# A change to a kernel

A Trainium2 kernel in raw Bass. Each change is traced through the code before it is run; then its result is given, and at the end why.

## The inputs

From the reference program:

~~~python
kernel_name = 'mk_xattn_ffn_d1_seqx_r4_61b588'
~~~

The reference program's inputs, by name, type and shape:

~~~text
x: float32 [4, 1024, 256]
ctx_1024: float32 [4, 77, 256]
fside_Bx16_0: float32 [4, 16]
L0_xattn_ln1_w: float32 [256]
L0_xattn_ln1_b: float32 [256]
L0_xattn_ln2_w: float32 [256]
L0_xattn_ln2_b: float32 [256]
L0_xattn_Wq: float32 [256, 1024]
L0_xattn_Wkv: float32 [256, 2048]
L0_xattn_Wout: float32 [1024, 256]
L0_ffn_Wr: float32 [256, 9]
L0_ffn_Wg: float32 [9, 256, 704]
L0_ffn_Wu: float32 [9, 256, 704]
L0_ffn_Wd: float32 [9, 704, 256]
~~~

## The kernel

This version passes the check below. Parts that the changes do not touch are left out, as marked.

~~~python
import math
from contextlib import ExitStack
import concourse.bass as bass
from concourse import mybir
F32 = mybir.dt.float32
F32R = mybir.dt.float32r
F16 = mybir.dt.float16
I32 = mybir.dt.int32
U32 = mybir.dt.uint32
ALU = mybir.AluOpType
ACT = mybir.ActivationFunctionType
AX_X = mybir.AxisListType.X
P = 128
B, S, D = 4, 1024, 256
M, H, DH = 77, 16, 64
INNER = H * DH
E, FI = 9, 704
KT = D // P
T = B * S // P
# ... lines 20 to 27 left out
BM = B * M
# ... lines 29 to 47 left out
PT_GROUPS = [(c, min(c + 4, KC)) for c in range(0, KC, 4)]
NG = len(PT_GROUPS)
W = 256
WB = W // P
REGION = B * S + W
MAX_TILES = B * S // W
EARLY = 3
EARLY_ROWS = EARLY * W
EARLY_SEEN = 27
NP = 2 * B * S // W - EARLY
NS = 8
SINGLES_AFTER = (2, 5, 9, 12, 16, 19, 23, 26)
SEGS = 2 * E
# ... lines 61 to 65 left out
FC = (FI + P - 1) // P
FHALF = FI - (FC - 1) * P
FULL = (FC - 1) * P
UNITS = FC // 2
# ... lines 70 to 73 left out
assert FHALF * 2 == P and len(PIECES) == 2 * UNITS
UNIT_COLS = [[(2 * u * P, min(2 * u + 2, FC) * P), (FI + FHALF + 2 * u * P, min(FI + FHALF + (2 * u + 2) * P, GU))] for u in range(UNITS)]
WEIGHT_SLOTS = 3
NOTES = 3
TILES = [(WB, n - EARLY) for n in range(EARLY)]
for pair in range(NP):
# ... lines 80 to 82 left out
NT = len(TILES)
TILE_UNITS = [UNITS if blocks > 1 else 2 for blocks, _ in TILES]
UNITS_TO = [sum(TILE_UNITS[:t]) for t in range(NT + 1)]
SILUS_TO = [sum(UNITS if blocks > 1 else 1 for blocks, _ in TILES[:t]) for t in range(NT + 1)]
BLOCKS_TO = [sum(blocks for blocks, _ in TILES[:t]) for t in range(NT + 1)]
def is_pair(t):
    return TILES[t][0] > 1
def half_of(t):
    return 0 if t < EARLY else t % 2
def gate_pieces_to(t):
    return (t - EARLY) * 2 * KT
def down_pieces_to(t):
    return (t - EARLY) * (len(PIECES) - 2 * KT)
def program(nc, x, ctx_rows, fside, ln1_w, ln1_b, ln2_w, ln2_b, wq, wkv, wout, wr, wg, wu, wd, wout_turned, out):
    valmat_dram = nc.dram_tensor("valmat_dram", (B, H, M, DE), F32).ap()
    expert_in = nc.dram_tensor("expert_in", (ROWS, ROW), F32).ap()
    with ExitStack() as ctx:
        def sem(name):
            return ctx.enter_context(nc.semaphore(name))
        def sb(name, shape, dt=F32, on=ctx):
            return on.enter_context(nc.sbuf_tensor(name, shape, dt))
        banks = ctx.enter_context(nc.psum_tensor("banks", [P, 8, 512], F32))
        bank = [banks[:, i, :] for i in range(8)]
        late = ExitStack()
# ... lines 107 to 111 left out
        late.close()
# ... lines 113 to 122 left out
        before = sb("before", [P, P], F16)
        ones_h = sb("ones_h", [P, P], F16)
        blank = sb("blank", [P, WB, ROW])
        tile_steps = sb("tile_steps", [P, MAX_TILES])
        half_steps = sb("half_steps", [P, MAX_TILES])
# ... lines 128 to 133 left out
        tile_ids = sb("tile_ids", [P, NP])
# ... lines 135 to 139 left out
        tile_table = sb("tile_table", [P, 3, NP], I32)
        single_table = sb("single_table", [P, 2, NS], I32)
        tail_row = sb("tail_row", [P, E], I32)
# ... lines 143 to 148 stand in the diff
        gate_den = [sb(f"gate_den{i}", [P, 1]) for i in range(2)]
        top_slot = [sb(f"top_slot{i}", [P, 2], I32) for i in range(4)]
        rows_on = ExitStack()
# ... lines 152 to 171 left out
        att = ExitStack()
# ... lines 173 to 180 left out
        prep = ExitStack()
# ... lines 182 to 188 left out
        prep.close()
        keymat = [sb(f"keymat_{n}", [P, B, KT * HKE], F32R, att) for n in ("hi", "lo")]
        prep = ExitStack()
        wq_head = sb("wq_head", [P, PAIRS, 2, D], F32, prep)
        k_head = sb("k_head", [P, PAIRS, 2, BM], F32, prep)
        early = ExitStack()
# ... lines 195 to 199 left out
        side_row = sb("side_row", [1, B * H], F32, early)
# ... lines 201 to 203 left out
        side = sb("side", [P, B, H], F32, early)
        side_scale = sb("side_scale", [P, B, H], F32, early)
        side_shift = sb("side_shift", [P, B, H], F32, early)
        early.close()
        val_st = [sb(f"val_st{i}", [P, STORE_HEADS, DE], F32, prep) for i in range(STORE_BUFFERS)]
        prep.close()
        prob = [sb(f"prob{i}", [P, HK], F32, att) for i in range(2)]
        prob_t = [[sb(f"prob_t{i}_{n}", [P, KC, P], F32R, att) for n in ("hi", "lo")] for i in range(2)]
        whole = ExitStack()
        late_f = sb("late_f", [P, 2, KC, DE], F32, whole)
        whole.close()
        valmat_hi = sb("valmat_hi", [P, 2, KC, DE], F32R, att)
        whole = ExitStack()
        valmat_f = sb("valmat_f", [P, 2, KC, DE], F32, whole)
        whole.close()
        valmat_lo = sb("valmat_lo", [P, 2, KC, DE], F32R, att)
        late_st = [x[:, 1, i:i + STORE_HEADS, :] for x in (late_f, valmat_f) for i in (0, STORE_HEADS)]
        att.close()
        ffn = ExitStack()
# ... lines 223 to 229 left out
               [sb("hid1_hi", [P, FC, W], F32R, ffn), hid1_lo]]
        res = [sb("res0", [P, WB, D], F32, ffn), res1]
        tok_gate = sb("tok_gate", [P, NOTES, WB], F32, ffn)
# ... lines 233 to 266 stand in the diff
        def gate_up_of(w):
            return w[:, 0:GUCOLS].rearrange("p (k f) -> p k f", k=KT)
        def down_of(w):
# ... lines 270 to 353 left out
        scattered = [sem(f"scattered{i}") for i in range(4)]
# ... lines 355 to 360 left out
        sums_stored = sem("sums_stored")
        last_stored = sem("last_stored")
# ... lines 363 to 373 left out
        fresh_ready = sem("fresh_ready")
# ... lines 375 to 393 left out
        pads_zeroed = sem("pads_zeroed")
# ... lines 395 to 399 left out
        PREP_V = 0
# ... lines 401 to 447 left out
        def has(s, lag):
            return 0 <= s - lag < T
# ... lines 450 to 464 left out
        def _(sp):
# ... lines 466 to 522 left out
            sp.dma_start(out[B * S:, :].rearrange("(a p) d -> p a d", p=P), blank[:, :, 0:D]).then_inc(sums_stored, 16)
# ... lines 524 to 572 left out
            sp.wait_ge(sums_stored, 16 * B)
            load_gate_up(most_expert, spare_wgt[:], early_gu_loaded)
            sp.wait_ge(scores_done, T * len(SCORE_BANKS))
            for i in range(4):
                sp.wait_ge(scattered[i], 32 * len(range(i, EARLY_SEEN, 4)))
# ... lines 578 to 593 left out
            for i in range(4):
                sp.wait_ge(scattered[i], 32 * (T // 4))
# ... lines 596 to 601 left out
            sp.wait_ge(fresh_ready, 1)
            load_pair_gate_up(1)
            sp.wait_ge(tok_turned, EARLY)
            sp.wait_ge(tok_noted, EARLY)
# ... lines 606 to 626 left out
            for t in range(EARLY, NT):
# ... lines 628 to 632 left out
                if t == EARLY + 1:
                    sp.wait_ge(singles_ready, 1)
                    sp.wait_ge(early_split, UNITS)
# ... lines 636 to 640 left out
            sp.wait_ge(added, BLOCKS_TO[NT] * 16)
        @block.gpsimd
        def _(pool):
# ... lines 644 to 733 left out
            def scatter(t, c):
                pool.wait_ge(rows_made, t * 3 + 3)
                pool.sem_inc(scatters_begun, 1)
                pool.wait_ge(slot_ready, t + 1)
                pool.sem_inc(scatters_begun, 1)
                for k in range(2):
                    nc.gpsimd.indirect_dma_start(
                        expert_in, bass.IndirectOffsetOnAxis(ap=top_slot[c % 4][:, k:k + 1], axis=0),
                        xn[c % 4][:, k, :], None).then_inc(scattered[c % 4], 16)
# ... lines 743 to 761 left out
                                        ).then_inc(prob_ready, 1)
            def step(s, c):
                if has(s, 3):
# ... lines 765 to 776 stand in the diff
                ahead = s // TB + 1
                if ahead < B:
                    if s % TB == STATS_DONE - 1:
                        x_variance(ahead)
                    elif s % TB == STATS_DONE:
                        x_root(ahead, 0)
                    elif s % TB == STATS_DONE + 1:
                        x_root(ahead, 1)
                    elif s % TB == STATS_DONE + 2:
# ... lines 786 to 796 left out
            scatter(T - 3, T - 3)
# ... lines 798 to 807 left out
            scatter(T - 2, T - 2)
            second_gate(T - 1, T - 1)
            scatter(T - 1, T - 1)
# ... lines 811 to 817 left out
            pool.wait_ge(sums_stored, 16 * (B + 1))
            pool.wait_ge(last_stored, 16)
            for t in range(NT):
                if t + 2 < NT:
# ... lines 822 to 825 left out
        def _(act):
# ... lines 827 to 840 left out
            for c in range(PAIRS):
                act.wait_ge(prep_made, PREP_V + c + 1)
                src = prep_bank(PREP_V + c)
                nc.scalar.activation(v_whole[:, :, c, :], src[:, 0:(CR - 1) * P].rearrange("p (r n) -> p r n", n=P), ACT.Copy)
                nc.scalar.activation(v_last[:, c, :], src[:, (CR - 1) * P:BM], ACT.Copy).then_inc(prep_moved, 1)
# ... lines 846 to 854 left out
            def round_router():
                for k in range(KT):
                    ins = nc.scalar.activation(keymat[0][:, :, k * HKE + HK:(k + 1) * HKE],
                                               wr_sb[:, k, :].unsqueeze(1).to_broadcast([P, B, EX]), ACT.Copy)
# ... lines 859 to 874 left out
            for m in range(MATS):
# ... lines 876 to 880 left out
                nc.scalar.activation(keymat[0][:, :, at:at + M], mat_bank(m)[:, 0:BM].rearrange("p (b k) -> p b k", b=B),
# ... lines 882 to 890 left out
            def softmax_exp(t, c, i):
                act.wait_ge(row_min_made, t * len(SCORE_BANKS) + i + 1)
                h0, h1 = SCORE_BANKS[i]
                for h in range(h0, h1):
                    ins = nc.scalar.activation(prob[c % 2][:, h * M:(h + 1) * M], bank[i][:, (h - h0) * M:(h - h0 + 1) * M],
                                               ACT.Exp, bias=row_min[c % 2][:, h:h + 1], scale=-1.0,
                                               accum_out=row_sum[c % 2][:, h:h + 1])
                ins.then_inc(exp_done, 1)
# ... lines 899 to 901 left out
            def prob_round(t, c, g):
                act.wait_ge(prob_turned, t * NG + (g + 1))
                c0, c1 = PT_GROUPS[g]
                for rows, m0, m1 in turned_chunks(c0, c1):
                    ins = nc.scalar.activation(prob_t[c % 2][0][0:rows, m0:m1, :],
# ... lines 907 to 918 stand in the diff
                if s % TB >= VALS_FROM and s // TB + 1 < B:
# ... lines 920 to 925 stand in the diff
                    turn_move(s, c)
                if has(s, 0):
# ... lines 928 to 936 stand in the diff
                    nc.scalar.activation(gap_exp[(c - 3) % 2][:], gap[(c - 3) % 2][:], ACT.Exp, scale=y_rstd[:]).then_inc(gap_exp_done, 1)
                if s == 1:
                    for g in range(len(VAL_CHUNKS)):
                        val_round(0, g)
                if s == T:
                    for u in range(1, UNITS):
                        early_round(u)
            def tok_move(t):
                act.wait_ge(tok_turned, t + 1)
                nc.scalar.activation(tokens_t(t, 0), turned_tokens(t), ACT.Copy).then_inc(tok_moved, 1)
            def weights_of(t):
                if not is_pair(t):
                    return spare_wgt[:]
                n = TILES[t][1]
                return loaded_weights(act.value_load(tile_table[0:1, 2, n:n + 1], min_val=0, max_val=WEIGHT_SLOTS - 1) if n else 0)
            def round_pieces(t, u, src):
                act.wait_ge(*weights_loaded(t, True))
                for p0, p1 in PIECES[2 * u:2 * u + 2]:
                    nc.scalar.activation(wgt_hi[half_of(t)][:, p0:p1], src[:, p0:p1], ACT.Copy).then_inc(weights_hi, 1)
            def round_down(t, src):
                act.wait_ge(*weights_loaded(t, False))
                if t > EARLY:
                    act.wait_ge(down_done, t - 1)
                for p0, p1 in PIECES[2 * KT:]:
                    nc.scalar.activation(wgt_hi[half_of(t)][:, p0:p1], src[:, p0:p1], ACT.Copy).then_inc(down_hi, 1)
            def early_round(u):
                if not u:
                    act.wait_ge(early_gu_loaded, WEIGHT_LOADS)
                hi, src = (gate_up_of(w) for w in (wgt_hi[0], spare_wgt))
                for c0, c1 in UNIT_COLS[u]:
                    ins = nc.scalar.activation(hi[:, :, c0:c1], src[:, :, c0:c1], ACT.Copy)
                ins.then_inc(early_hi, 1)
# ... lines 969 to 972 left out
            def silu(t, u):
                q = (UNITS_TO[t] + u) % 2
                act.wait_ge(gu_done, UNITS_TO[t] + u + 1)
                if u < UNITS - 1:
                    nc.scalar.activation(gate_act[q][:], unit_banks(t, u)[:, :, 0:W], ACT.Silu).then_inc(silu_done, 1)
                else:
                    nc.scalar.activation(gate_act[q][:, 0, :], unit_banks(t, u)[:, 0, 0:W], ACT.Silu)
                    nc.scalar.activation(gate_act[q][FHALF:P, 1, :], unit_banks(t, u)[0:FHALF, 1, 0:W], ACT.Silu).then_inc(silu_done, 1)
# ... lines 981 to 983 left out
            def hid_round(t, u):
                q, i = (UNITS_TO[t] + u) % 2, t % 2
                act.wait_ge(hid_made, UNITS_TO[t] + u + 1)
                if u < UNITS - 1:
                    nc.scalar.activation(hid[i][0][:, 2 * u:2 * u + 2, :], hid_f[q][:], ACT.Copy).then_inc(hid_hi, 1)
                else:
                    nc.scalar.activation(hid[i][0][:, FC - 2, :], hid_f[q][:, 0, :], ACT.Copy)
                    nc.scalar.activation(hid[i][0][0:FHALF, FC - 1, :], hid_f[q][0:FHALF, 1, :], ACT.Copy).then_inc(hid_hi, 1)
# ... lines 992 to 999 left out
            def res_move(t):
                i = t % 2
                act.wait_ge(tok_noted, t + 1)
                if t > 1:
                    act.wait_ge(added, BLOCKS_TO[t - 1] * 16)
                for a in range(TILES[t][0]):
# ... lines 1006 to 1011 stand in the diff
                own = weights_of(t) if t >= EARLY else None
                for u in range(UNITS):
                    silu(t, u)
                    if ahead and u < UNITS - 1:
                        round_pieces(t + 1, u, src)
                    hid_round(t, u)
                    if u == UNITS - 2:
                        if t < NT - 1:
# ... lines 1020 to 1027 stand in the diff
                src = None if last else weights_of(t + 1)
                single_silu(t)
                if not last:
                    round_pieces(t + 1, 0, src)
                    tok_move(t + 1)
                    round_pieces(t + 1, 1, src)
                if last:
                    round_down(t, spare_wgt[:])
                res_move(t - 1)
# ... lines 1037 to 1041 left out
            silu(0, 0)
            early_down_round()
            hid_round(0, 0)
            silu(0, 1)
            tok_move(1)
            hid_round(0, 1)
            silu(0, 2)
            hid_round(0, 2)
            silu(1, 0)
            hid_round(1, 0)
            silu(1, 1)
            tok_move(2)
            silu(1, 2)
# ... lines 1055 to 1065 stand in the diff
                    single_step(t)
            res_move(NT - 1)
        @block.tensor
        def _(pe):
# ... lines 1070 to 1079 left out
            nc.tensor.matmul(bank[2][:, P:P + B * H], ones[0:1, :], side_row[:], start=True, stop=True).then_inc(small_turned, 1)
# ... lines 1081 to 1165 left out
            def turn_probs(t, c, g):
                c0, c1 = PT_GROUPS[g]
                if c * NG + g >= 2:
                    pe.wait_ge(prob_split, t * NG + (g - 1))
                for m in range(c0, c1):
                    n = P if m < KC - 1 else KLAST
                    mm = nc.tensor.transpose(bank[3 + (c * NG + g) % 2][0:n, (m - c0) * P:(m - c0 + 1) * P],
                                             prob[c % 2][:, m * P:m * P + n], ident[:])
                mm.then_inc(prob_turned, 1)
            def tok_turn(t):
                i, blocks = t % 2, TILES[t][0]
                pe.wait_ge(*tokens_loaded(t))
                if t > 1:
                    pe.wait_ge(tok_split, t - 1)
                    if not is_pair(t - 2):
                        pe.wait_ge(hid_ready, UNITS_TO[t - 1])
                for k in range(KT):
                    for a in range(blocks):
                        mm = nc.tensor.transpose(turned_tokens(t)[:, k, a * P:(a + 1) * P], tok[i][:, a, k * P:(k + 1) * P], ident[:])
                mm.then_inc(tok_turned, 1)
# ... lines 1186 to 1193 left out
            def gate_up(t, u, between=None):
                i = t % 2
                pe.wait_ge(*gate_up_split(t, u))
                pe.wait_ge(tok_split, t + 1)
                unit_free(t, u)
                w = [gate_up_of(x[half_of(t)]) for x in (wgt_hi, wgt_lo)]
                for f in range(2 * u, 2 * u + 2):
                    if between is not None and f % 2:
                        between()
                    starts = [(0, f * P), (W, FI + FHALF + f * P)] if f < FC - 1 else [(0, FULL)]
                    for at, col in starts:
                        for k in range(KT):
                            mm = product(unit_banks(t, u)[:, f % 2, at:at + W], [x[:, k, col:col + P] for x in w],
                                         [x[:, k, :] for x in tok_t[i]], k == 0, k == KT - 1)
                mm.then_inc(gu_done, 1)
            def attend(t, c, g):
                pe.wait_ge(prob_split, t * NG + (g + 1))
# ... lines 1211 to 1216 left out
            def ranks(t):
                pe.wait_ge(picks_ready, t + 1)
                nc.tensor.matmul(bank[7][:, 16:16 + E], before[:], picks[:], start=True, stop=False)
                mm = nc.tensor.matmul(bank[7][:, 16:16 + E], ones_h[:], picks_sum[:], start=False, stop=True)
                if t == T - 1:
                    nc.tensor.matmul(bank[7][:, 32:32 + E], ones_h[:], picks[:], start=True, stop=False)
                    mm = nc.tensor.matmul(bank[7][:, 32:32 + E], ones_h[:], picks_sum[:], start=False, stop=True)
                mm.then_inc(ranks_done, 1)
            def step(s, c):
                if s == 2:
                    for moved in val_moved:
                        pe.wait_ge(moved, VALS // 2)
                if has(s, 2):
# ... lines 1230 to 1237 stand in the diff
                    for i in range(len(SCORE_BANKS)):
                        if i == len(SCORE_BANKS) - 1 and has(s, 2):
                            turn_probs(s - 2, c - 2, NG - 1)
                        if not s:
                            pe.wait_ge(mat_lo, keys_for(i))
                            if i == len(SCORE_BANKS) - 1:
                                pe.wait_ge(wr_cols_split, 1)
# ... lines 1245 to 1254 stand in the diff
                    if c > 2:
                        pe.wait_ge(att_added, s - 2)
                    for g in range(NG):
# ... lines 1258 to 1263 stand in the diff
                if has(s, 3) and s != T and s < T + 2:
                    ranks(s - 3)
            for s in range(T + 2):
# ... lines 1267 to 1273 stand in the diff
                pe.wait_ge(tok_split, t + 1)
                w = [gate_up_of(x) for x in (wgt_hi[i], wgt_lo[i])]
                for n in range(3):
# ... lines 1277 to 1292 left out
            def down(t):
                i, blocks = t % 2, TILES[t][0]
                pe.wait_ge(*down_split(t))
                pe.wait_ge(hid_ready, UNITS_TO[t + 1] - (t == NT - 1))
                if t > 1:
                    pe.wait_ge(res_ready, BLOCKS_TO[t - 1])
                elif t:
# ... lines 1300 to 1313 left out
                if t == NT - 1:
# ... lines 1315 to 1326 left out
            def pair_step(t):
                for u in range(UNITS):
                    gate_up(t, u)
                    if u == UNITS - 2:
                        if t < NT - 1:
                            tok_turn(t + 1)
                        down(t - 1)
            def single_step(t):
                single_gate_up(t)
                if t + 1 < NT:
                    tok_turn(t + 1)
                down(t - 1)
                hid_turn(t)
            for u in range(UNITS - 1):
                gate_up(1, u)
# ... lines 1342 to 1348 stand in the diff
                    single_step(t)
            down(NT - 1)
        @block.vector
        def _(dve):
            def settle():
                dve.drain()
# ... lines 1355 to 1367 left out
            nc.vector.tensor_copy(side[:].rearrange("p b h -> p (b h)"), bank[2][:, P:P + B * H]).then_inc(small_made, 1)
# ... lines 1369 to 1405 left out
            for c in range(PAIRS):
# ... lines 1407 to 1409 left out
                for i in range(2):
                    own = slice(i * DH, (i + 1) * DH)
                    other = slice((1 - i) * DH, (2 - i) * DH)
                    keys = bank[4 + c % 4][own, 0:BM].rearrange("p (b k) -> p b k", b=B)
                    for rows, by in ((own, side_scale), (other, side_shift)):
                        ins = nc.vector.tensor_tensor(k_head[rows, c, i, :].rearrange("p (b k) -> p b k", b=B), keys,
                                                      by[own, :, 2 * c + i].unsqueeze(2).to_broadcast([DH, B, M]), ALU.mult)
                ins.then_inc(keys_moved, 1)
            def mat_rest(m):
# ... lines 1419 to 1422 left out
                src = mat_bank(m)[:, 0:BM].rearrange("p (b k) -> p b k", b=B)
                nc.vector.tensor_tensor(lo, src, hi.bitcast(F32), ALU.subtract).then_inc(mat_lo, 1)
# ... lines 1425 to 1452 left out
            for m in range(X_OFF_AT, MATS):
                if m == X_OFF_AT:
                    dve.wait_ge(wr_cols_hi, 1)
                    for k in range(KT):
                        hi, lo = (z[:, :, k * HKE + HK:(k + 1) * HKE] for z in keymat)
                        ins = nc.vector.tensor_tensor(lo, wr_sb[:, k, :].unsqueeze(1).to_broadcast([P, B, EX]), hi.bitcast(F32),
# ... lines 1459 to 1467 left out
            def prob_rest(t, c, g):
                c0, c1 = PT_GROUPS[g]
                dve.wait_ge(prob_moved, t * NG + (g + 1))
                for rows, m0, m1 in turned_chunks(c0, c1):
                    hi, lo = (p[0:rows, m0:m1, :] for p in prob_t[c % 2])
                    ins = nc.vector.tensor_tensor(lo, turned_bank(c, g, rows, m0 - c0, m1 - c0), hi.bitcast(F32), ALU.subtract)
                ins.then_inc(prob_split, 1)
# ... lines 1475 to 1482 left out
            def normalise(t, c):
                dve.wait_ge(y_rstd_made, t + 1)
                if c >= 4:
                    dve.wait_ge(scattered[c % 4], ((t - c) // 4 + c // 4) * 32)
# ... lines 1487 to 1500 left out
            def softmax_inv(t, c):
                dve.wait_ge(exp_done, (t + 1) * len(SCORE_BANKS))
                nc.vector.reciprocal(row_inv[c % 2][:], row_sum[c % 2][:]).then_inc(inv_done, 1)
            def all_logits(t, c):
                settle()
                nc.vector.scalar_tensor_tensor(out=centre[:], in0=wr_sum[:, 0:E], scalar=y_mv[:, 0:1], in1=x_logits[c % 4][:],
                                               op0=ALU.mult, op1=ALU.subtract)
                settle()
                nc.vector.tensor_tensor(logits[:], bank[6][:, D:D + E], centre[:], ALU.subtract).then_inc(att_added, 1)
# ... lines 1510 to 1540 left out
                nc.vector.reciprocal(xn[c % 4][:, 0, GATE:GATE + 1], gate_den[c % 2][:]).then_inc(gate_made, 1)
            def step(s, c):
                if has(s, 3):
# ... lines 1544 to 1549 stand in the diff
                if has(s, 0):
                    softmax_min(s, c, 0)
# ... lines 1552 to 1563 stand in the diff
                    own_logits(s, c)
                    softmax_min(s, c, 2)
                if has(s, 3):
                    top_two(c - 3)
                if has(s, 2):
                    prob_rest(s - 2, c - 2, NG - 1)
                if s == T:
                    tok_rest(0)
                    early_rest(0)
                if has(s, -1):
# ... lines 1574 to 1579 left out
                if has(s, 3):
                    normalise(s - 3, c - 3)
                    route()
                if not s:
                    softmax_inv(s, c)
                ahead = s // TB + 1
                if ahead < B:
                    t = ahead * TB + 2 * (s % TB)
                    if s % TB < STATS_DONE and t >= X_PARTS[1][1]:
                        token_stats(t, t + 2)
# ... lines 1590 to 1595 stand in the diff
            def table_counts():
                nc.vector.scalar_tensor_tensor(out=rows_end[:], in0=most[:], scalar=-float(EARLY_ROWS), in1=next_row[:],
                                               op0=ALU.mult, op1=ALU.add)
                settle()
                nc.vector.tensor_tensor(pair_rows[:], rows_end[:], pair_start[:], ALU.subtract)
                nc.vector.tensor_tensor(count[:], rows_end[:], region_start[:], ALU.subtract)
                settle()
            def tiles_over(rows, steps, to):
                nc.vector.tensor_tensor(tile_used[:], rows[:].unsqueeze(2).to_broadcast([P, E, MAX_TILES]),
                                        steps[:].unsqueeze(1).to_broadcast([P, E, MAX_TILES]), ALU.is_gt)
                settle()
                nc.vector.tensor_reduce(to[:], tile_used[:], AX_X, ALU.add)
                settle()
            def table_tiles():
                tiles_over(pair_rows, half_steps, tiles_of)
                nc.vector.tensor_tensor_scan(tiles_upto[:], ones[:, 0:E], tiles_of[:], 0.0, ALU.mult, ALU.add)
                nc.vector.tensor_scalar(jump[:], tiles_of[:], -float(W), float(REGION), ALU.mult, ALU.add)
                settle()
            def table_experts():
                nc.vector.tensor_tensor(past[:], tile_ids[:].unsqueeze(2).to_broadcast([P, NP, E]),
                                        tiles_upto[:].unsqueeze(1).to_broadcast([P, NP, E]), ALU.is_ge)
                settle()
                nc.vector.tensor_reduce(table_f[:, 0, :], past[:], AX_X, ALU.add)
                settle()
                nc.vector.tensor_tensor(past[:], past[:], jump[:].unsqueeze(1).to_broadcast([P, NP, E]), ALU.mult)
                nc.vector.tensor_scalar(expert_f[:], table_f[:, 0, :], float(E - 1), None, ALU.min)
                nc.vector.tensor_tensor(shifted[0:1, :], table_f[0:1, 0, :], most_id[0:1, 0:1].to_broadcast([1, NP]), ALU.is_equal)
                settle()
            def table_rows():
                nc.vector.tensor_reduce(table_f[:, 1, :], past[:], AX_X, ALU.add)
                nc.vector.tensor_copy(tile_table[:, 0, :], expert_f[:])
                settle()
                nc.vector.scalar_tensor_tensor(out=shifted[0:1, :], in0=shifted[0:1, :], scalar=float(EARLY_ROWS), in1=table_f[0:1, 1, :],
                                               op0=ALU.mult, op1=ALU.add)
                settle()
                nc.vector.scalar_tensor_tensor(out=tile_table[0:1, 1, :], in0=tile_ids[0:1, :], scalar=float(W), in1=shifted[0:1, :],
                                               op0=ALU.mult, op1=ALU.add).then_inc(table_ready, 1)
            def table_slots():
                nc.vector.memset(changed[:, 0:1], 0.0)
                nc.vector.tensor_tensor(changed[:, 1:NP], expert_f[:, 1:NP], expert_f[:, 0:NP - 1], ALU.not_equal)
                settle()
                nc.vector.tensor_tensor_scan(rank[:], ones[:, 0:NP], changed[:], 0.0, ALU.mult, ALU.add)
                nc.vector.tensor_copy(fresh[:], changed[:])
                settle()
                for i in range(2):
                    nc.vector.tensor_scalar(turns[:, i, :], rank[:], float((i + 1) * WEIGHT_SLOTS), -float(WEIGHT_SLOTS), ALU.is_ge, ALU.mult)
                settle()
                nc.vector.tensor_tensor(rank[:], rank[:], turns[:, 0, :], ALU.add)
                settle()
                nc.vector.tensor_tensor(tile_table[:, 2, :], rank[:], turns[:, 1, :], ALU.add).then_inc(fresh_ready, 1)
            def single_segments():
                nc.vector.memset(capped[:, 0:1], float(NP))
                nc.vector.memset(seg_start[:, SEGS:SEGS + 1], float(E * REGION))
                nc.vector.memset(seg_expert[:], 1.0)
                nc.vector.scalar_tensor_tensor(out=start_row[:], in0=most[:], scalar=float(EARLY_ROWS), in1=region_start[:],
                                               op0=ALU.mult, op1=ALU.add)
                tiles_over(count, tile_steps, tiles_ceil)
                nc.vector.memset(seg_expert[:, E - 1:E], 1.0 - E)
                nc.vector.memset(seg_expert[:, SEGS - 1:SEGS], 0.0)
                nc.vector.tensor_tensor(tiles_ceil[:], tiles_ceil[:], tiles_of[:], ALU.subtract)
                nc.vector.tensor_scalar(capped[:, 1:], tiles_upto[:], float(NP), None, ALU.max)
                nc.vector.scalar_tensor_tensor(out=seg_start[:, 0:E], in0=tiles_of[:], scalar=float(W), in1=start_row[:],
                                               op0=ALU.mult, op1=ALU.add)
                settle()
                nc.vector.tensor_scalar(seg_len[:, 0:E], tiles_ceil[:], 0.0, None, ALU.max)
                nc.vector.tensor_tensor(seg_len[:, E:], capped[:, 1:], capped[:, 0:E], ALU.subtract)
                settle()
                nc.vector.tensor_scalar(seg_len[:, E:], seg_len[:, E:], float(WB), None, ALU.mult)
                settle()
                nc.vector.scalar_tensor_tensor(out=seg_start[:, E:SEGS], in0=seg_len[:, E:], scalar=-float(P), in1=seg_start[:, 0:E],
                                               op0=ALU.mult, op1=ALU.add)
                nc.vector.tensor_tensor_scan(seg_upto[:], ones[:, 0:SEGS], seg_len[:], 0.0, ALU.mult, ALU.add)
                settle()
            def single_rows():
                nc.vector.scalar_tensor_tensor(out=seg_jump[:], in0=seg_len[:], scalar=-float(P), in1=seg_start[:, 1:], op0=ALU.mult, op1=ALU.add)
                nc.vector.tensor_tensor(single_past, tile_ids[:, 0:NS].unsqueeze(2).to_broadcast([P, NS, SEGS]),
                                        seg_upto[:].unsqueeze(1).to_broadcast([P, NS, SEGS]), ALU.is_ge)
                settle()
                nc.vector.tensor_tensor(seg_jump[:], seg_jump[:], seg_start[:, 0:SEGS], ALU.subtract)
                nc.vector.tensor_tensor(single_used, single_past, seg_expert[:].unsqueeze(1).to_broadcast([P, NS, SEGS]), ALU.mult)
                settle()
                nc.vector.tensor_reduce(single_f[:, 0, :], single_used, AX_X, ALU.add)
                nc.vector.tensor_tensor(single_past, single_past, seg_jump[:].unsqueeze(1).to_broadcast([P, NS, SEGS]), ALU.mult)
                settle()
                nc.vector.tensor_reduce(single_f[:, 1, :], single_past, AX_X, ALU.add)
                nc.vector.tensor_copy(single_table[:, 0, :], single_f[:, 0, :])
                settle()
                nc.vector.tensor_scalar(single_f[:, 1, :], single_f[:, 1, :], seg_start[:, 0:1], None, ALU.add)
                settle()
                nc.vector.scalar_tensor_tensor(out=single_table[:, 1, :], in0=tile_ids[:, 0:NS], scalar=float(P), in1=single_f[:, 1, :],
                                               op0=ALU.mult, op1=ALU.add).then_inc(singles_ready, 1)
            def zero_pads(i):
                return nc.vector.memset(down_of(wgt_lo[i])[FHALF:P, FC - 1, :].bitcast(U32), 0)
            def early_rest(u):
                dve.wait_ge(early_hi, u + 1)
                hi, lo, src = (gate_up_of(w) for w in (wgt_hi[0], wgt_lo[0], spare_wgt))
                for c0, c1 in UNIT_COLS[u]:
                    ins = nc.vector.tensor_tensor(lo[:, :, c0:c1], src[:, :, c0:c1], hi[:, :, c0:c1].bitcast(F32), ALU.subtract)
                ins.then_inc(early_split, 1)
            def early_down_rest():
                zero_pads(0)
                for n, (p0, p1) in enumerate(PIECES[2 * KT:]):
                    rows = FHALF if n else P
                    dve.wait_ge(early_hi, UNITS + n + 1)
                    nc.vector.tensor_tensor(wgt_lo[0][0:rows, p0:p1], spare_wgt[0:rows, p0:p1],
                                            wgt_hi[0][0:rows, p0:p1].bitcast(F32), ALU.subtract).then_inc(early_down_split, 1)
            def tok_rest(t):
                dve.wait_ge(tok_moved, t + 1)
                nc.vector.tensor_tensor(tokens_t(t, 1), turned_tokens(t), tokens_t(t, 0).bitcast(F32), ALU.subtract).then_inc(tok_split, 1)
            def weights_of(t):
                if not is_pair(t):
                    return spare_wgt[:]
                n = TILES[t][1]
                return loaded_weights(dve.value_load(tile_table[0:1, 2, n:n + 1], min_val=0, max_val=WEIGHT_SLOTS - 1) if n else 0)
            def rest_pieces(t, u, src):
                i = t % 2
                for n in range(2 * u, 2 * u + 2):
                    p0, p1 = PIECES[n]
                    dve.wait_ge(weights_hi, gate_pieces_to(t) + n + 1)
                    nc.vector.tensor_tensor(wgt_lo[i][:, p0:p1], src[:, p0:p1], wgt_hi[i][:, p0:p1].bitcast(F32), ALU.subtract
                                            ).then_inc(weights_split, 1)
            def rest_down(t, src):
                i = t % 2
                for n, (p0, p1) in enumerate(PIECES[2 * KT:]):
                    rows = FHALF if n else P
                    dve.wait_ge(down_hi, down_pieces_to(t) + n + 1)
                    nc.vector.tensor_tensor(wgt_lo[i][0:rows, p0:p1], src[0:rows, p0:p1],
                                            wgt_hi[i][0:rows, p0:p1].bitcast(F32), ALU.subtract).then_inc(down_split_made, 1)
            def hidden(t, u):
                q = (UNITS_TO[t] + u) % 2
                dve.wait_ge(silu_done, SILUS_TO[t] + u + 1)
                if u < UNITS - 1:
                    nc.vector.tensor_tensor(hid_f[q][:], gate_act[q][:], unit_banks(t, u)[:, :, W:2 * W], ALU.mult).then_inc(hid_made, 1)
                else:
                    nc.vector.tensor_tensor(hid_f[q][:, 0, :], gate_act[q][:, 0, :], unit_banks(t, u)[:, 0, W:2 * W], ALU.mult)
                    nc.vector.tensor_tensor(hid_f[q][0:FHALF, 1, :], gate_act[q][FHALF:P, 1, :], unit_banks(t, u)[FHALF:P, 1, 0:W], ALU.mult
                                            ).then_inc(hid_made, 1)
# ... lines 1733 to 1743 left out
            def hid_rest(t, u):
                q = (UNITS_TO[t] + u) % 2
                dve.wait_ge(hid_hi, UNITS_TO[t] + u + 1)
                hi, lo = hid[t % 2]
                if u < UNITS - 1:
                    nc.vector.tensor_tensor(lo[:, 2 * u:2 * u + 2, :], hid_f[q][:], hi[:, 2 * u:2 * u + 2, :].bitcast(F32), ALU.subtract
                                            ).then_inc(hid_ready, 1)
                else:
                    nc.vector.tensor_tensor(lo[:, FC - 2, :], hid_f[q][:, 0, :], hi[:, FC - 2, :].bitcast(F32), ALU.subtract)
                    nc.vector.tensor_tensor(hi[FHALF:P, FC - 1, :], hid_f[q][0:FHALF, 1, :], hi[0:FHALF, FC - 1, :].bitcast(F32),
                                            ALU.subtract).then_inc(hid_ready, 1)
# ... lines 1755 to 1763 left out
            def pair_step(t):
                src = weights_of(t + 1) if t < NT - 1 else None
                own = weights_of(t) if t >= EARLY else None
                for u in range(UNITS):
                    hidden(t, u)
                    if t < NT - 1 and u < UNITS - 1:
                        rest_pieces(t + 1, u, src)
                    hid_rest(t, u)
                    if u == UNITS - 2:
                        if t < NT - 1:
# ... lines 1774 to 1779 stand in the diff
                    prob_rest(T - 1, T - 1, g)
# ... lines 1781 to 1789 stand in the diff
                add_attention(T - 1)
                early_rest(2)
                all_logits(T - 1, T - 1)
# ... lines 1793 to 1797 left out
                hidden(0, 1)
                tok_rest(1)
                allot(T - 1, T - 1)
                first_gate(T - 1, T - 1)
            def single_step(t):
                last = t == NT - 1
                src = None if last else weights_of(t + 1)
                single_hidden(t)
                if not last:
                    rest_pieces(t + 1, 0, src)
                    tok_rest(t + 1)
                    rest_pieces(t + 1, 1, src)
# ... lines 1810 to 1820 left out
            hid_rest(0, 0)
            table_counts()
            hidden(0, 2)
            hid_rest(0, 1)
            table_tiles()
# ... lines 1826 to 1847 stand in the diff
                    single_step(t)
_INS = ["x", "ctx_1024", "fside_Bx16_0", "L0_xattn_ln1_w", "L0_xattn_ln1_b", "L0_xattn_ln2_w", "L0_xattn_ln2_b",
        "L0_xattn_Wq", "L0_xattn_Wkv", "L0_xattn_Wout", "L0_ffn_Wr", "L0_ffn_Wg", "L0_ffn_Wu", "L0_ffn_Wd"]
def kernel(**inputs):
# ... lines 1852 to 1863 left out
    args.append(nc.dram_tensor("result", (B * S + W, D), F32, kind="ExternalOutput").ap())
    program(nc, *args)
    r = run_bass_kernel_spmd(nc, [arrays], core_ids=[0])
    return r.results[0]["result"][:B * S].reshape(B, S, D)
~~~

## The check

Each version is built for the chip and then run in the instruction-level simulator with its race detector on. The run must end, and the outputs must be finite and agree with the reference within bounds. A version can fail by a data race, a semaphore race, a deadlock, NaN or inf, wrong values, a read of memory that it has not written, or a refusal by the build. The simulator fills memory that was never written with NaN and refuses most reads of bytes that still belong to an earlier tile.

## Change 1, to the kernel above

~~~diff
--- before.py
+++ after.py
@@ -143,6 +143,34 @@
         fresh = sb("fresh", [P, NP], I32)
         most_id = sb("most_id", [P, 8], U32)
         most = sb("most", [P, E])
+        tables = ExitStack()
+        count = sb("count", [P, E], F32, tables)
+        tiles_of = sb("tiles_of", [P, E], F32, tables)
+        tiles_upto = sb("tiles_upto", [P, E], F32, tables)
+        jump = sb("jump", [P, E], F32, tables)
+        past = sb("past", [P, NP, E], F32, tables)
+        changed = sb("changed", [P, NP], F32, tables)
+        expert_f = sb("expert_f", [P, NP], F32, tables)
+        rank = sb("rank", [P, NP], F32, tables)
+        turns = sb("turns", [P, 2, NP], F32, tables)
+        tile_used = sb("tile_used", [P, E, MAX_TILES], F32, tables)
+        single_room = sb("single_room", [P, NS * SEGS], F32, tables)
+        tiles_ceil = sb("tiles_ceil", [P, E], F32, tables)
+        capped = sb("capped", [P, E + 1], F32, tables)
+        seg_len = sb("seg_len", [P, SEGS], F32, tables)
+        seg_start = sb("seg_start", [P, SEGS + 1], F32, tables)
+        seg_upto = sb("seg_upto", [P, SEGS], F32, tables)
+        seg_jump = sb("seg_jump", [P, SEGS], F32, tables)
+        seg_expert = sb("seg_expert", [P, SEGS], F32, tables)
+        table_f = sb("table_f", [P, 2, NP], F32, tables)
+        single_f = sb("single_f", [P, 2, NS], F32, tables)
+        shifted = sb("shifted", [P, NP], F32, tables)
+        start_row = sb("start_row", [P, E], F32, tables)
+        rows_end = sb("rows_end", [P, E], F32, tables)
+        pair_rows = sb("pair_rows", [P, E], F32, tables)
+        single_past = past[:].rearrange("p j e -> p (j e)")[:, 0:NS * SEGS].rearrange("p (k s) -> p k s", s=SEGS)
+        single_used = single_room[:].rearrange("p (k s) -> p k s", s=SEGS)
+        tables.close()
         xn = [sb(f"xn{i}", [P, 2, ROW]) for i in range(4)]
         gap = [sb(f"gap{i}", [P, 1]) for i in range(2)]
         gap_exp = [sb(f"gap_exp{i}", [P, 1]) for i in range(2)]
@@ -233,34 +261,6 @@
         tok_id = sb("tok_id", [P, NOTES, WB], I32, ffn)
         wgt = sb("wgt", [P, WEIGHT_SLOTS, WCOLS], F32, ffn)
         wgt_hi.append(sb("wgt_hi1", [P, WCOLS], F32R, ffn))
-        tables = ExitStack()
-        count = sb("count", [P, E], F32, tables)
-        tiles_of = sb("tiles_of", [P, E], F32, tables)
-        tiles_upto = sb("tiles_upto", [P, E], F32, tables)
-        jump = sb("jump", [P, E], F32, tables)
-        past = sb("past", [P, NP, E], F32, tables)
-        changed = sb("changed", [P, NP], F32, tables)
-        expert_f = sb("expert_f", [P, NP], F32, tables)
-        rank = sb("rank", [P, NP], F32, tables)
-        turns = sb("turns", [P, 2, NP], F32, tables)
-        tile_used = sb("tile_used", [P, E, MAX_TILES], F32, tables)
-        single_room = sb("single_room", [P, NS * SEGS], F32, tables)
-        tiles_ceil = sb("tiles_ceil", [P, E], F32, tables)
-        capped = sb("capped", [P, E + 1], F32, tables)
-        seg_len = sb("seg_len", [P, SEGS], F32, tables)
-        seg_start = sb("seg_start", [P, SEGS + 1], F32, tables)
-        seg_upto = sb("seg_upto", [P, SEGS], F32, tables)
-        seg_jump = sb("seg_jump", [P, SEGS], F32, tables)
-        seg_expert = sb("seg_expert", [P, SEGS], F32, tables)
-        table_f = sb("table_f", [P, 2, NP], F32, tables)
-        single_f = sb("single_f", [P, 2, NS], F32, tables)
-        shifted = sb("shifted", [P, NP], F32, tables)
-        start_row = sb("start_row", [P, E], F32, tables)
-        rows_end = sb("rows_end", [P, E], F32, tables)
-        pair_rows = sb("pair_rows", [P, E], F32, tables)
-        single_past = past[:].rearrange("p j e -> p (j e)")[:, 0:NS * SEGS].rearrange("p (k s) -> p k s", s=SEGS)
-        single_used = single_room[:].rearrange("p (k s) -> p k s", s=SEGS)
-        tables.close()
         wgt_lo.append(sb("wgt_lo1", [P, WCOLS], F32R, ffn))
         ffn.close()
         rows_on.close()
@@ -765,12 +765,14 @@
                     y_root(s - 3)
                 if has(s, 1):
                     divide(s - 1, (c - 1) % 2)
+                if s == T:
+                    scatter(s - 5, c - 5)
                 if has(s, 4):
                     make_rows(s - 4, c - 4)
                 behind = s >= T
                 if behind and has(s, 3):
                     gate_sum(s - 3, c - 3)
-                if has(s, 4):
+                if has(s, 4) and s != T - 1:
                     scatter(s - 4, c - 4)
                 if not behind and has(s, 3):
                     gate_sum(s - 3, c - 3)
@@ -907,12 +909,14 @@
                                                turned_bank(c, g, rows, m0 - c0, m1 - c0), ACT.Copy)
                 ins.then_inc(prob_moved, 1)
             def step(s, c):
+                if s == T:
+                    softmax_exp(s - 1, c - 1, 2)
                 if has(s, 2):
                     for g in range(NG - 1):
                         prob_round(s - 2, c - 2, g)
                 if s == T + 1:
                     nc.scalar.activation(row_sum[0][:, 1:2], eps[:], ACT.Silu)
-                if has(s, 1) and s > 1:
+                if has(s, 1) and 1 < s < T:
                     softmax_exp(s - 1, c - 1, 2)
                 if has(s, -1):
                     normed_plus_one(s + 1, (c + 1) % 2)
@@ -920,6 +924,9 @@
                     val_round(s // TB + 1, s % TB - VALS_FROM)
                 if has(s, 0):
                     softmax_exp(s, c, 0)
+                if s == T:
+                    tok_move(0)
+                    early_round(0)
                 if has(s, 2):
                     prob_round(s - 2, c - 2, NG - 1)
                 if has(s, -1):
@@ -928,9 +935,6 @@
                     softmax_exp(s, c, 1)
                 if not s:
                     softmax_exp(s, c, 2)
-                if s == T:
-                    tok_move(0)
-                    early_round(0)
                 if has(s, 3) and s - 3 < T - POOL_GAPS:
                     act.wait_ge(gap_ready, s - 2)
                     act.wait_ge(y_rstd_made, s - 2)
@@ -1006,6 +1010,19 @@
                     act.wait_ge(down_done, t + 1 + (a if t == NT - 1 else 0))
                     nc.scalar.activation(res[i][:, a, :], result_bank(t, a), ACT.Copy, scale=tok_gate[:, t % NOTES, a:a + 1]
                                          ).then_inc(res_ready, 1)
+            def last_early_step(t):
+                src = weights_of(t + 1)
+                silu(t, 0)
+                round_pieces(t + 1, 0, src)
+                hid_round(t, 0)
+                silu(t, 1)
+                round_pieces(t + 1, 1, src)
+                tok_move(t + 1)
+                hid_round(t, 1)
+                act.wait_ge(last_stored, 16)
+                res_move(t - 1)
+                silu(t, 2)
+                hid_round(t, 2)
             def pair_step(t):
                 ahead = EARLY - 1 <= t < NT - 1
                 src = weights_of(t + 1) if ahead else None
@@ -1020,8 +1037,6 @@
                             tok_move(t + 1)
                         if t >= EARLY:
                             round_down(t, own)
-                        if t == 2:
-                            act.wait_ge(last_stored, 16)
                         res_move(t - 1)
             def single_step(t):
                 last = t == NT - 1
@@ -1055,11 +1070,11 @@
             hid_round(1, 1)
             hid_round(1, 2)
             res_move(0)
-            for t in range(2, NT):
-                if t == EARLY:
-                    act.wait_ge(fresh_ready, 1)
-                    act.wait_ge(pads_zeroed, 1)
-                    act.wait_ge(sums_stored, 16 * (B + 1))
+            last_early_step(EARLY - 1)
+            act.wait_ge(fresh_ready, 1)
+            act.wait_ge(pads_zeroed, 1)
+            act.wait_ge(sums_stored, 16 * (B + 1))
+            for t in range(EARLY, NT):
                 if is_pair(t):
                     pair_step(t)
                 else:
@@ -1230,8 +1245,10 @@
                     pe.wait_ge(prob_ready, s - 1)
                     for g in range(NG - 1):
                         turn_probs(s - 2, c - 2, g)
+                if s == T:
+                    tok_turn(0)
                 if s == T + 1:
-                    gate_up(0, 0)
+                    gate_up(0, 0, between=lambda: turn_probs(s - 2, c - 2, NG - 1))
                     ranks(T - 3)
                 if has(s, 0):
                     pe.wait_ge(zn_split, s + 1)
@@ -1245,10 +1262,6 @@
                         else:
                             pe.wait_ge(exp_done, (s - 1) * len(SCORE_BANKS) + i + 1)
                         scores(s, c, i).then_inc(scores_done, 1)
-                elif has(s, 2):
-                    turn_probs(s - 2, c - 2, NG - 1)
-                if s == T:
-                    tok_turn(0)
                 if has(s, -1):
                     turn(s, c)
                 if has(s, 2):
@@ -1258,6 +1271,8 @@
                         if (s - 2) % TB == 0:
                             pe.wait_ge(valmat_split, (s - 2) // TB * len(VAL_CHUNKS) + 2 + g)
                         mm = attend(s - 2, c - 2, g)
+                        if s == T and not g:
+                            turn_probs(s - 2, c - 2, NG - 1)
                     mm.then_inc(att_done, 1)
                 for m in late_vals(s):
                     val(m)
@@ -1267,7 +1282,8 @@
                 step(s, s)
             gate_up(0, 1)
             tok_turn(1)
-            gate_up(0, 2, between=lambda: ranks(T - 1))
+            gate_up(0, 2)
+            ranks(T - 1)
             def single_gate_up(t):
                 i = t % 2
                 pe.wait_ge(*gate_up_split(t, 0))
@@ -1342,7 +1358,12 @@
             tok_turn(2)
             gate_up(1, UNITS - 1)
             down(0)
-            for t in range(2, NT):
+            for u in range(UNITS - 1):
+                gate_up(2, u)
+            down(1)
+            tok_turn(EARLY)
+            gate_up(2, UNITS - 1)
+            for t in range(EARLY, NT):
                 if is_pair(t):
                     pair_step(t)
                 else:
@@ -1544,6 +1565,9 @@
                     add_attention(s - 3)
                 if s == EARLY_SEEN + 4:
                     find_most()
+                if s == T:
+                    all_logits(s - 3, c - 3)
+                    softmax_inv(s - 1, c - 1)
                 if has(s, 2):
                     for g in range(NG - 1):
                         prob_rest(s - 2, c - 2, g)
@@ -1552,12 +1576,12 @@
                 if s == 2:
                     for g in range(2, len(VAL_CHUNKS)):
                         val_rest(0, g)
-                if has(s, 3):
+                if has(s, 3) and s < T:
                     all_logits(s - 3, c - 3)
                 if has(s, 4):
                     first_gate(s - 4, c - 4)
                     allot(s - 4, c - 4)
-                if has(s, 1) and s > 1:
+                if has(s, 1) and 1 < s < T:
                     softmax_inv(s - 1, c - 1)
                 if has(s, 0):
                     softmax_min(s, c, 1)
@@ -1590,6 +1614,8 @@
                     if s % TB >= VALS_FROM:
                         val_rest(ahead, s % TB - VALS_FROM)
             def table_ends():
+                for i in range(2):
+                    dve.wait_ge(scattered[i], 32 * (T // 4))
                 nc.vector.tensor_copy(next_row[:], bank[7][:, 32:32 + E])
                 settle()
                 nc.vector.tensor_copy(tail_row[:], next_row[:]).then_inc(tail_row_made, 1)
@@ -1774,6 +1800,19 @@
                             tok_rest(t + 1)
                         if t >= EARLY:
                             rest_down(t, own)
+            def last_early_step(t):
+                src = weights_of(t + 1)
+                hidden(t, 0)
+                rest_pieces(t + 1, 0, src)
+                hid_rest(t, 0)
+                hidden(t, 1)
+                rest_pieces(t + 1, 1, src)
+                tok_rest(t + 1)
+                hid_rest(t, 1)
+                single_segments()
+                hidden(t, 2)
+                single_rows()
+                hid_rest(t, 2)
             def drain():
                 add_attention(T - 2)
                 for g in range(NG - 1):
@@ -1781,9 +1820,9 @@
                 all_logits(T - 2, T - 2)
                 first_gate(T - 3, T - 3)
                 allot(T - 3, T - 3)
+                prob_rest(T - 1, T - 1, NG - 1)
                 early_rest(1)
                 top_two(T - 2)
-                prob_rest(T - 1, T - 1, NG - 1)
                 normalise(T - 2, T - 2)
                 route()
                 hidden(0, 0)
@@ -1826,22 +1865,19 @@
             hidden(1, 0)
             early_down_rest()
             hid_rest(0, 2)
-            tok_rest(2)
-            settle()
-            hidden(1, 1)
             table_experts()
             table_rows()
+            tok_rest(2)
+            hidden(1, 1)
             dve.wait_ge(sums_stored, 16 * (B + 1))
             hid_rest(1, 0)
             table_slots()
             hidden(1, 2)
             hid_rest(1, 1)
-            single_segments()
             hid_rest(1, 2)
-            single_rows()
-            settle()
             zero_pads(1).then_inc(pads_zeroed, 1)
-            for t in range(EARLY - 1, NT):
+            last_early_step(EARLY - 1)
+            for t in range(EARLY, NT):
                 if is_pair(t):
                     pair_step(t)
                 else:
~~~

### Trace

1. The diff, hunk by hunk.
 - SBUF: the `tables` scratch moves from under `wgt_lo1` to under `xn`.
 - Pool: `scatter(T-5)` moves from step T-1 to step T, ahead of `make_rows(T-4)`.
 - ACT: at s == T, `softmax_exp(T-1, ., 2)` goes first, and `tok_move(0)`, `early_round(0)` precede `prob_round(T-2, ., 2)`. Tile 2 gets `last_early_step`.
 - PE: `tok_turn(0)` is earlier. `turn_probs` of the last group runs between attend groups at T and inside `gate_up(0, 0)` at T+1. `ranks(T-1)` follows `gate_up(0, 2)`. `down(1)` precedes `tok_turn(3)`.
 - DVE: `all_logits` and `softmax_inv` are earlier at T. `table_ends` waits on `scattered[0..1]`. The drain order changes, the table work moves, and two `settle()` calls go.

2. Scratch size. T = 32, NP = 29, MAX_TILES = 16, SEGS = 18, NS = 8. The first four rows take 144 B, `past` 29*9*4 = 1044, `changed`, `expert_f`, `rank` and `turns` 580, `tile_used` 576, `single_room` 576, `tiles_ceil` to `seg_expert` 440, `table_f` 232, `single_f` 64, `shifted` 116, the last three 108. That is 3880 B. `xn[0]` and `xn[1]` take 16*ROW bytes. ROW's definition is left out, but `xn` has a gate column and `blank[:, :, 0:D]` shows ROW is at least D = 256, so at least 4096 B. Unpadded, the scratch stays in xn[0] and xn[1]. Any allocator padding is not printed and cannot be charged. Space does not grow.

3. Does a scatter still read these bytes when the tables are written? Tiles 28 and 29 are the last in xn[0] and xn[1]. Each slot gets eight scatters of two DMAs, 16*2*8 = 256, and `dve.wait_ge(scattered[i], 32 * (T // 4))` asks for 256. The Trainium skill's DMA page says the full count means all data has landed, and nothing increments beyond it. Tiles 30 and 31 use xn[2] and xn[3]. Both slots are covered.

4. Can that wait hang? `scatter(29)` needs `slot_ready` 30, from `allot(T - 3, T - 3)` in the DVE drain, ahead of the table work. Pool issues scatter 29 before 30 and 31 and before `second_gate(T-1)`. The exact call of `table_ends` is left out, but it reads bank 7 columns 32:41, written by `ranks(T-1)`, so it follows the last routing. No cycle appears.

5. Delayed `scatter(27)`. Rows 27 are complete at step 31, and `allot(27)` is in DVE step 31. The next user of xn[3] is `normalise(31)`, which waits for 7*32 = 224 on `scattered[3]`, including tile 27. `top_slot[3]` is next written by `allot(31)`, later still. Skip at 31, issue at 32: once only, before `scatter(28)`. The printed count on `scatters_begun` keeps its order.

6. ACT at T: `softmax_exp(31, ., 2)` writes `prob[1]`. Could PE still be turning `prob[1]` for tile 29? `prob_round(29, ., 2)` in ACT step 31 waited for that turn and precedes on the same queue. Its input waits `row_min_made` 96, made in DVE step 31. `softmax_inv(31)` then needs `exp_done` 96, now the first work of ACT step 32. `row_inv[1]` was last read by divide 29, before the turns of tile 29 that DVE consumed in step 31. These close.

7. `all_logits(29)` follows `add_attention(29)` and opens with `settle()`. It still precedes `first_gate(28)`, so the order of writes to `logits` is the old one.

8. PE `tok_turn(0)`. Is its PSUM bank free that early? It used to follow a wait for `prob_split` 91; now the last such wait is 90, from `turn_probs(30, ., 1)`. 90 means `prob_rest(29, ., 2)`, hence ACT past `softmax_exp(31, ., 0)`, but not `softmax_exp(31, ., 1)`. Bank 0 would be closed and bank 1 would not. The old 91 did not order the third exp, nor `allot(28)` on bank 7, so banks 2 and 7 would have been unsafe already. `turned_tokens` is left out, so its bank is unknown; this stays a residual risk.

9. Turns of the last group. At T, c = 30, g = 2: (92) % 2 = 0, bank 3, guarded by `prob_split` 91, which `attend(30, ., 0)` already awaited. Attention accumulates elsewhere, and `mm` is reassigned by groups 1 and 2. At T+1, `between` fires for f = 1 only: (95) % 2 = 1, bank 4, waiting 94. DVE makes 94 in its drain after `add_attention(30)`, whose attention PE finished at step T. `ranks(T-3)` follows, before `allot(T-3)` needs it. Every group is turned exactly once.

10. Cycle check at T. ACT `tok_move(0)` waits for PE's `tok_turn(0)`, which now precedes attend. SP's token load needs scatters only through tile 26. `prob_round(30, ., 2)` waits on the turn after attend group 0, whose rest is 91. Attend group 2 needs 93, which DVE gives before `tok_rest(0)`. It advances. `wgt_hi[0]` and `tok_t` placement is left out.

11. Drain and early tiles. `prob_rest(31, ., 2)` ahead of `early_rest(1)` depends on ACT `prob_round` only. `ranks(T-1)` after `gate_up(0, 2)`: that unit needs `early_split` 3 and the first unit consumed, both before `allot(T-1)` on DVE. UNITS = 3: PE runs gate 0, gate 1, `down(1)`, `tok_turn(3)`, gate 2. `down(1)` needs `hid_ready` 6, from `hid_rest(1, 2)` before the new step. ACT and DVE then both do pieces, tokens, hidden unit 1 in matching order. `last_stored` is still awaited before `res_move(1)`.

12. Removed settles. `table_tiles()` ends in `settle()`, and so does `table_experts()`. `single_segments()` drains several times before `weights_of(4)` loads `tile_table` slot 2; `weights_of(3)` has n = 0 and loads nothing. `zero_pads(1)` and `rest_pieces(3, ...)` no longer overlay live tables, so running `single_rows()` after them is harmless. It also ends its sources with settles between dependent pairs.

13. SP at t = 4 waits `singles_ready`, now later, after `hidden(2, 2)`. That needs PE's `tok_turn(3)` and the gate weights of tile 3, which belong to earlier SP work: `load_pair_gate_up(1)` is already the next pair. No printed line makes them depend on t = 4.

14. Forecast. The riskiest new access is the table writes over xn[0] and xn[1], closed by the two waits for 256. What remains is the unseen bank of `turned_tokens(0)` and unseen padding, either of which would give a race. No printed line shows a failure, so passing is the likelier outcome.

Verdict before the run: it passes the check (chance of passing: 75 in 100).

### Result

The version failed with a data race.

~~~text
RaceCondition: Single-core race (core 0)
WRITE(rows_end) without proper synchronization with prior op READ(xn2) that updates scattered2 to 240, but this WRITE only waited on scattered2 >= 224. The prior op is SDMA packets on SWDGE queue 0 (qPoolDynamic) engines 0,1,2,3,4,5,6,7,8,9,10,11,12,13,14,15 (#60 on engine 0).
Prior Instruction I-6212 :  PL DMACopy out=[dt.float32@expert_in_set:[[258, 40448], [1, 258]]] in=[dt.float32@xn2_set:[[516, 128], [1, 258]], dt.int32@top_slot2_set:[[2, 128], [1, 1]], R[Pool_last_index_6210]] queue=qPoolDynamic mode=Copy oob_is_err=True cce_op=AluOpType.bypass single_packet=False ant_dge_precooked=False  update:S[scattered2]+=16
Current Instruction I-19702 : DVE TensorScalarPtr out=[dt.float32@rows_end_set:[[9, 128], [1, 9]]] in=[dt.float32@most_set:[[9, 128], [1, 9]], -768, dt.float32@next_row_set:[[9, 128], [1, 9]]] op0=AluOpType.mult reverse0=False op1=AluOpType.add reverse1=False apply_transpose=False is_tensor_scalar_addr=False is_scalar_tensor_tensor=True is_tensor_tensor_scan=False negate_second_output=False 
~~~

## Trying a fix

`rows_end`, written in `table_counts`, shares bytes with `xn[2]`. The message's 240 is the count after tile 30's first scatter: seven earlier tiles give 7*32 = 224, plus 16. DVE had waited only for 224. ROW is 258, so one `xn` tile takes 2064 B, 2080 B padded to 32 B; `xn[2]` likely starts at 4160. Step 2 totalled the scratch unpadded. Padded, everything through `shifted` ends at 4160; `start_row`, `rows_end` and `pair_rows` reach 4352, inside `xn[2]`. The move under `xn`, guarded by `for i in range(2)`, set this off. A repair can wait for both DMAs of tile 30, count 256, before the first of those three writes. The head of `table_counts` covers all three, holds back nothing earlier, and needs no new layout.

~~~diff
--- before.py
+++ after.py
@@ -1621,4 +1621,5 @@
                 nc.vector.tensor_copy(tail_row[:], next_row[:]).then_inc(tail_row_made, 1)
             def table_counts():
+                dve.wait_ge(scattered[2], 32 * (T // 4))
                 nc.vector.scalar_tensor_tensor(out=rows_end[:], in0=most[:], scalar=-float(EARLY_ROWS), in1=next_row[:],
                                                op0=ALU.mult, op1=ALU.add)
~~~

The wait for 256 counts all eight scatters of `xn[2]`, so `rows_end`, `pair_rows` and the later `start_row` follow its last read; 4352 B ends well before `xn[3]`. Space is unchanged. `scatter(T - 2, T - 2)` precedes the last tile's gate and scatter on Pool and likely needs only DVE work ahead of `table_counts`, so a deadlock is unlikely. What remains is a fault in the reordered early tiles that this race hid. Chance of passing: 84 in 100.

The patched version failed with a data race.

~~~text
RaceCondition: Single-core race (core 0)
WRITE(hid_f0) without proper synchronization with prior op READ(hid_f0) which is DVE instruction #1011, but this WRITE is only synchronized with DVE instructions through #1010.
Prior Instruction I-19767 : DVE TensorTensor wait:S[hid_hi]>=5 out=[dt.float32r@hid1_lo_set+512:[[1536, 128], [1, 512]]] in=[dt.float32@hid_f0_set:[[512, 128], [1, 512]], dt.float32@hid1_hi_set+512:[[1536, 128], [1, 512]]] op=AluOpType.subtract  update:S[hid_ready]++1
Current Instruction I-19773 : DVE TensorTensor wait:S[silu_done]>=7 out=[dt.float32@hid_f0_set:[[512, 128], [1, 512]]] in=[dt.float32@gate_act0_set:[[512, 128], [1, 512]], dt.float32@banks_set+256:[[4096, 128], [512, 2], [1, 256]]] op=AluOpType.mult  update:S[hid_made]++1
~~~

### A second try, on top of the first

The first race, on `rows_end`, is gone; another that it hid now shows. The WRITE is `hidden(2, 0)`, waiting `silu_done` 7, with q = 6 % 2 = 0. The READ is `hid_rest(1, 1)`, waiting `hid_hi` 5, also on `hid_f[0]`. DVE issues `hidden(1, 2)`, `hid_rest(1, 1)`, `hid_rest(1, 2)`, `zero_pads(1)`, `hidden(2, 0)`. The wait for `hid_hi` 6 in `hid_rest(1, 2)` proves only that `hidden(1, 2)`, before the read, is complete. Formerly `single_segments()`, `single_rows()` and a `settle()` drained in between; the change moved the first two and dropped the third. One drain after the read is enough for a repair. Restoring `settle()` before `zero_pads(1)` supplies it. Other reuses in tiles 1 to 3 have table drains or a wait for a later DVE instruction between.

~~~diff
--- before.py
+++ after.py
@@ -1877,4 +1877,5 @@
             hid_rest(1, 1)
             hid_rest(1, 2)
+            settle()
             zero_pads(1).then_inc(pads_zeroed, 1)
             last_early_step(EARLY - 1)
~~~

The drain completes `hid_rest(1, 1)` and `hid_rest(1, 2)` before `hidden(2, 0)` and `hidden(2, 1)` rewrite `hid_f`. `hidden(2, 2)` and `hidden(3, 0)` follow the settles of `single_segments()`, and `hidden(3, 1)` follows the `hid_hi` wait of `hid_rest(3, 0)`. A drain adds no count, space or wait on another engine, so no deadlock. A later hidden fault, such as a PSUM bank around `tok_turn(EARLY)`, remains the main risk. Chance of passing: 85 in 100.

The patched version passed the check.

The last run bears out both mends: neither race returns and the check passes, though the patched version was not run on a chip. The drain was not tried without the first wait. Both cure: DVE now orders the reported writes after the reads. Given up are the overlap of `table_counts` with tile 30's scatter and one of the two `settle()` removals. A `settle()` right after `zero_pads(1)` would also precede `hidden(2, 0)`. "2080 B padded to 32 B" rests on an allocator rule that no line prints. That tile 30's scatters need no DVE work after `table_counts` rests on calls in left-out lines; the passing run met no deadlock.

## Why change 1 failed

`tables.close()` lets `xn` reuse the scratch bytes, so each scratch write has to be ordered after the last scatter of every slot that it reaches, as by a wait for that slot's full completion count. Before the change the scratch lay under `wgt_lo1`, away from `xn`. A chip could be harmed: by the Trainium skill's DMA page only the full count shows that a DMA is finished, so the write may corrupt a row being scattered (not run).

The second fault has its own rule: in the check, order of issue on DVE does not prove that an earlier read is finished. A rewrite of `hid_f` needs a drain, or a wait that shows the read itself or a later DVE compute instruction complete. Whether a chip could meet this second fault was not shown: the read and the write stand in one in-order queue, with `hid_rest(1, 2)` and `zero_pads(1)` between them.

The trace in hindsight. Step 2 went wrong: "Any allocator padding is not printed and cannot be charged." It compared 3880 B of raw data with a floor of 4096 B and treated the 216 B gap as enough, although 24 small tensors, eight of them 36 B, were being packed. Rounding each 36 B row to 64 B alone adds 224 B, more than that gap.

Step 3 then closed with "Both slots are covered", which is true of slots 0 and 1 but did not test slot 2, although it had noted that tiles 30 and 31 use `xn[2]` and `xn[3]`. The 224 quoted for `xn[3]` in step 5 has a twin on `scattered[2]`. Step 14 repeated the closure while naming padding as a residual risk, and still favoured a pass.

Step 12 tested the removed settles, and the move of `single_rows()`, for the tables alone. It did not ask which other DVE buffers those drains had ordered, so the reuse of `hid_f[0]` went unseen. Step 14's other residual, the bank of `turned_tokens(0)`, is in neither message, and the patched version passes with it unchanged.

To carry over. When scratch is overlaid on a ring of buffers and only some slots are awaited, add up the scratch with each tensor's allocation rounding and check that the last tensor ends inside the awaited slots. When a drain is moved or removed, check every buffer that the engine reuses across it, not only the data it was written for.
